# A change to a kernel

A Trainium2 kernel in Tile for eight cores. Each change is traced through the code before it is run; then its result is given, and at the end why.

## The inputs

From the reference program:

~~~python
kernel_name = 'mk_seq_postln_d1_jaxref_r2_3c4de4'
_drawn_inputs = setup_float32
def setup_float32(seed: int=0):
    np.random.seed(seed)
    _w = jnp.asarray
    def _L0_attn_setup():
        import jax, jax.numpy as jnp
        import numpy as np
        B, S, D_IN, D_H = (8, 1024, 512, 512)
        LR = 0.01
        key = jax.random.key(0)
        ks = jax.random.split(key, 6)
        return {'in_seq': jax.random.normal(ks[0], (B, S, D_IN), jnp.float32), 'theta_K': jax.random.normal(ks[1], (D_H, D_IN), jnp.float32) * 0.02, 'theta_V': jax.random.normal(ks[2], (D_H, D_IN), jnp.float32) * 0.02, 'theta_Q': jax.random.normal(ks[3], (D_H, D_IN), jnp.float32) * 0.02, 'W0': jax.random.normal(ks[4], (D_H, D_H), jnp.float32) * 0.02, 'b0': jnp.zeros((D_H,), jnp.float32)}
    _L0_attn_in = _L0_attn_setup()
    def _L0_ffn_setup():
        import jax, jax.numpy as jnp
        import numpy as np
        E = 8
        K = 2
        key = jax.random.key(0)
        ks = jax.random.split(key, 8)
        B, T, d = (4, 1024, 512)
        h = 4 * d // E
        s = 0.02
        X = jax.random.normal(ks[0], (B, T, d), jnp.float32)
        routing_W = jax.random.normal(ks[1], (E, d), jnp.float32) * s
        expert_bias = jnp.zeros((E,), jnp.float32)
        sW1 = jax.random.normal(ks[2], (d, h), jnp.float32) * s
        sb1 = jnp.zeros((h,), jnp.float32)
        sW2 = jax.random.normal(ks[3], (h, d), jnp.float32) * s
        sb2 = jnp.zeros((d,), jnp.float32)
        rW1 = jax.random.normal(ks[4], (E, d, h), jnp.float32) * s
        rb1 = jnp.zeros((E, h), jnp.float32)
        rW2 = jax.random.normal(ks[5], (E, h, d), jnp.float32) * s
        rb2 = jnp.zeros((E, d), jnp.float32)
        return dict(X=X, routing_W=routing_W, expert_bias=expert_bias, sW1=sW1, sb1=sb1, sW2=sW2, sb2=sb2, rW1=rW1, rb1=rb1, rW2=rW2, rb2=rb2)
    _L0_ffn_in = _L0_ffn_setup()
    _d = {'L0_attn_in_seq': _L0_attn_in['in_seq'], 'L0_attn_theta_K': _L0_attn_in['theta_K'], 'L0_attn_theta_V': _L0_attn_in['theta_V'], 'L0_attn_theta_Q': _L0_attn_in['theta_Q'], 'L0_attn_W0': _L0_attn_in['W0'], 'L0_attn_b0': _L0_attn_in['b0'], 'L0_ffn_routing_W': _L0_ffn_in['routing_W'], 'L0_ffn_expert_bias': _L0_ffn_in['expert_bias'], 'L0_ffn_sW1': _L0_ffn_in['sW1'], 'L0_ffn_sb1': _L0_ffn_in['sb1'], 'L0_ffn_sW2': _L0_ffn_in['sW2'], 'L0_ffn_sb2': _L0_ffn_in['sb2'], 'L0_ffn_rW1': _L0_ffn_in['rW1'], 'L0_ffn_rb1': _L0_ffn_in['rb1'], 'L0_ffn_rW2': _L0_ffn_in['rW2'], 'L0_ffn_rb2': _L0_ffn_in['rb2']}
    _x0 = _d['L0_attn_in_seq']
    _d['L0_attn_in_seq'] = jax.random.normal(jax.random.fold_in(jax.random.key(0), 1), (2, 4096, 512), dtype=_x0.dtype)
    del _x0
    return _d
def setup_float32(seed=0):
    import zlib
    import numpy as np
    out = dict(_drawn_inputs(seed))
    spreads = {'L0_attn_b0': (0.0, 0.1),
     'L0_ffn_expert_bias': (0.0, 0.1),
     'L0_ffn_sb1': (0.0, 0.506),
     'L0_ffn_sb2': (0.0, 0.1),
     'L0_ffn_rb1': (0.0, 0.324),
     'L0_ffn_rb2': (0.0, 0.1)}
    factors = {'L0_attn_theta_K': 3.154, 'L0_attn_theta_V': 3.217}
    for name, (base, spread) in spreads.items():
        noise = np.random.default_rng([zlib.crc32(name.encode()), seed]).standard_normal(out[name].shape)
        drawn = base * np.exp(spread * noise) if base else spread * noise
        out[name] = jnp.asarray(drawn.astype(out[name].dtype))
    for name, factor in factors.items():
        out[name] = (out[name] * factor).astype(out[name].dtype)
    return out
def setup_inputs():
    return {k: jnp.asarray(v).astype(jnp.bfloat16) for k, v in setup_float32(0).items()}
~~~

## The kernel

This version passes the check below. Lines that stand in the diff are not repeated here, as marked.

~~~python
import concourse.bass as bass
import concourse.tile as tile
from concourse import mybir
from concourse.libnrt import PhysicalAddress, get_dma_mask_from_physical, logical_to_physical_core_id
BF = mybir.dt.bfloat16
F32 = mybir.dt.float32
U32 = mybir.dt.uint32
ALU = mybir.AluOpType
ACT = mybir.ActivationFunctionType
P = 128
NB = 8
T = NB * P
D = 512
KC = 4
H = 256
E = 8
BETA = 0.01 * 2.0 / D
EPS = 1e-5
GROUPS = [list(range(8))]
SF = KC * 513 + 8
AF = 2 * KC * P + P
def input_shard_spec():
    seg = ("core_b", "hbm")
    return {
        "L0_attn_in_seq": ("core_a", seg, None),
        "L0_attn_theta_V": (seg, None),
        "L0_attn_W0": (seg, None),
        "L0_attn_b0": (seg,),
    }
NARM = 512
def _target(arm, rank):
    lg = arm.logical - arm.logical % 8 + rank
    ph = logical_to_physical_core_id(lg, arm.node_id_4, trn_type="TRN2")
    return ph, PhysicalAddress.from_phys(ph, node_id=arm.node_id_4)
def _engines(arm, ph):
    return [e for e in range(16) if get_dma_mask_from_physical(arm.pa.phys, ph) >> e & 1]
def _mask(engines):
    return sum(1 << e for e in engines)
def kernel(tc, ins, outs):
    nc = tc.nc
# ... lines 41 to 53 stand in the diff
                nc.scalar.activation(dst, src, ACT.Copy, scale=scale, bias=bias or 0.0)
        else:
            if scale is None:
                nc.vector.tensor_copy(dst, src)
            elif bias is None:
# ... lines 59 to 71 stand in the diff
        W1 = const.tile([P, 9, KC, H], BF, name="W1")
        W2 = const.tile([P, 9, 2, D], BF, name="W2")
        b1 = const.tile([P, 18], F32, name="b1")
        b2 = const.tile([16, D], BF, name="b2")
        rWT = const.tile([P, KC, E], BF, name="rWT")
        eb = const.tile([1, E], BF, name="eb")
        ident = const.tile([P, P], BF, name="ident")
        ones = const.tile([P, P], BF, name="ones")
        sAll = const.tile([P, 4, SF], BF, name="sAll")
        rcv = const.tile([P, 4, AF], BF, name="rcv")
        cc = es.enter_context(tc.collective(
            replica_groups=GROUPS, sems=2 + NPIECE,
            shared_outs=[sAll[:], rcv[:]] + [r[:, :, :, :] for r in res_out]))
        def to_group(dst_of, src_of, sem):
            for arm in tc.SwitchCoreId([mybir.EngineType.Pool], n=NARM):
                rank = arm.logical % 8
                for c in range(4):
                    ph, pa = _target(arm, rank - rank % 4 + c)
                    cc.remote_dma(dst_of(rank % 4), src_of(c), remote_sem=sem, pid=pa.pnc, routing_id=pa.rid,
                                  dma_engine_mask=_mask(_engines(arm, ph)))
        wk = es.enter_context(tc.tile_pool(name="wk", bufs=2))
        at = tc.tile_pool(name="attn", bufs=1)
        ap_ = at.__enter__()
        thK = ap_.tile([P, KC, D], BF, name="thK")
        thQ = ap_.tile([P, KC, D], BF, name="thQ")
        thV = ap_.tile([P, D], BF, name="thV")
        W0 = ap_.tile([P, D], BF, name="W0")
        b0 = ap_.tile([1, P], BF, name="b0")
        nhalf = const.tile([P, 1], F32, name="nhalf")
        nc.gpsimd.memset(nhalf[:], -0.5)
        xv = x_in[0].rearrange("(n p) d -> p n d", p=P)
        def ld_x(eng, i):
            eng.dma_start(out=xh[:, i, 0:D], in_=xv[:, i, :])
        ld_x(nc.sync, 0)
        nc.scalar.dma_start(out=thK[:], in_=ins["L0_attn_theta_K"][:, :].rearrange("(c p) d -> p c d", p=P))
        for i in range(1, NB):
            ld_x(nc.sync, i)
        nc.scalar.dma_start(out=W0[:], in_=ins["L0_attn_W0"][:, :])
        nc.scalar.dma_start(out=thV[:], in_=ins["L0_attn_theta_V"][:, :])
        nc.scalar.dma_start(out=b0[:], in_=ins["L0_attn_b0"][None, :])
        nc.sync.dma_start(out=thQ[:], in_=ins["L0_attn_theta_Q"][:, :].rearrange("(c p) d -> p c d", p=P))
        nc.sync.dma_start(out=W1[:, 0:8], in_=ins["L0_ffn_rW1"][:, :, :].rearrange("e (c p) h -> p e c h", p=P))
        nc.sync.dma_start(out=W1[:, 8], in_=ins["L0_ffn_sW1"][:, :].rearrange("(c p) h -> p c h", p=P))
        nc.sync.dma_start(out=W2[:, 0:8], in_=ins["L0_ffn_rW2"][:, :, :].rearrange("e (c p) d -> p e c d", p=P))
        nc.sync.dma_start(out=W2[:, 8], in_=ins["L0_ffn_sW2"][:, :].rearrange("(c p) d -> p c d", p=P))
        nc.sync.dma_start(out=b2[0:8, :], in_=ins["L0_ffn_rb2"][:, :])
        nc.sync.dma_start(out=b2[8:9, :], in_=ins["L0_ffn_sb2"][None, :])
        nc.sync.dma_start(out=eb[:], in_=ins["L0_ffn_expert_bias"][None, :])
        nc.gpsimd.memset(ones[:], 1.0)
# ... lines 121 to 131 stand in the diff
        def transpose_to(dst, srcs):
# ... lines 133 to 147 stand in the diff
            for m in range(KC):
                a = pst()
                for k in range(KC):
# ... lines 151 to 206 stand in the diff
            TT2 = inv.tile([P, NB, P], BF, name="TT2", tag="TT")
            for h in range(2):
                js = range(4 * h, 4 * h + 4)
# ... lines 210 to 247 stand in the diff
            for (c0, c1) in halves:
# ... lines 249 to 255 stand in the diff
                mm(a[:, c:c + 1], lhsT=Kh[:, i, c * P:(c + 1) * P], rhs=Zx[:, i, D:D + 1], start=(i == 0), stop=(i == NB - 1))
        for i in range(NB):
            mm(a[:, 4:5], lhsT=ones[:], rhs=Zx[:, i, D:D + 1], start=(i == 0), stop=(i == NB - 1))
# ... lines 259 to 329 stand in the diff
            nc.vector.bn_stats(stt[:], y)
            nc.vector.bn_aggr(mv[:, 0:2], stt[:])
            nc.vector.tensor_scalar(mv[:, 1:2], mv[:, 1:2], EPS, None, op0=ALU.add)
            nc.gpsimd.tensor_tensor(mv[:, 2:3], mv[:, 1:2], nhalf[:, 0:1], op=ALU.pow)
# ... lines 334 to 341 stand in the diff
            tb = slice(i * P, (i + 1) * P)
# ... lines 343 to 352 stand in the diff
        for i in range(NB):
            attn_out(i)
            if i >= 2:
                attn_T(i - 2)
        b1r = wk.tile([18, P], BF, name="b1r", bufs=1)
        nc.sync.dma_start(out=b1r[0:16, :], in_=ins["L0_ffn_rb1"][:, :].rearrange("e (c p) -> (e c) p", p=P))
        nc.sync.dma_start(out=b1r[16:18, :], in_=ins["L0_ffn_sb1"][:].rearrange("(c p) -> c p", p=P))
        rWr = wk.tile([E, D], BF, name="rWr", bufs=1)
        nc.sync.dma_start(out=rWr[:], in_=ins["L0_ffn_routing_W"][:, :])
        t = pst((P, 18), BF)
        nc.tensor.transpose(t[:], b1r[:], ident[0:18, 0:18])
        nc.vector.tensor_copy(b1[:], t[:])
        t = pst((P, KC, E), BF)
        for k in range(KC):
            nc.tensor.transpose(t[:, k, :], rWr[:, k * P:(k + 1) * P], ident[0:E, 0:E])
        nc.vector.tensor_copy(rWT[:], t[:])
        inv_p.__exit__(None, None, None)
        at.__exit__(None, None, None)
        fp = es.enter_context(tc.tile_pool(name="ffn", bufs=1))
        gate = fp.tile([P, NB, E], F32, name="gate")
        mask = fp.tile([P, NB, E], F32, name="mask")
        cmb = fp.tile([P, NB, 16], BF, name="cmb")
        cT = fp.tile([16, T], BF, name="cT")
        cbc = fp.tile([P, E, T], BF, name="cbc")
        res = fp.tile([P, NB, D], BF, name="res")
        iota8 = fp.tile([P, E], F32, name="iota8")
        nc.gpsimd.iota(iota8[:], pattern=[[1, E]], base=0, channel_multiplier=0, allow_small_or_imprecise_dtypes=True)
        nc.gpsimd.memset(cmb[:], 0.0)
        nc.gpsimd.memset(cmb[:, :, 8:9], 1.0)
        hs = [fp.tile([P, 18, 512], BF, name="hs%d" % n) for n in range(2)]
        def gate_h(n, e, m):
            q = 2 * e + m
            nc.vector.tensor_tensor(hs[n][:, q, :], hs[n][:, q, :], cbc[:, e, n * 512:(n + 1) * 512], op=ALU.mult)
        def ffn1(n, e, gated=True):
            for m in range(2):
                a = pst()
                for k in range(KC):
                    mm(a[:], lhsT=W1[:, e, k, m * P:(m + 1) * P], rhs=x2T[:, k, n * 512:(n + 1) * 512],
                       start=(k == 0), stop=(k == KC - 1))
                q = 2 * e + m
                nc.scalar.activation(hs[n][:, q, :], a[:], ACT.Silu, bias=b1[:, q:q + 1])
                if e < 8 and gated:
                    gate_h(n, e, m)
        def routing(blocks):
            i0, i1 = blocks[0], blocks[-1] + 1
            a = pst((P, len(blocks), E))
            for i in blocks:
                tb = slice(i * P, (i + 1) * P)
                for k in range(KC):
                    mm(a[:, i - i0, :], lhsT=x2T[:, k, tb], rhs=rWT[:, k, :], start=(k == 0), stop=False)
                mm(a[:, i - i0, :], lhsT=ones[0:1, :], rhs=eb[:], start=False, stop=True)
            nc.vector.tensor_copy(L[:, i0:i1, :], a[:])
            for i in blocks:
                m8 = wk.tile([P, 8], F32, name="m8", tag="m8")
                i8 = wk.tile([P, 8], U32, name="i8", tag="i8")
                f8 = wk.tile([P, 8], F32, name="f8", tag="f8")
                nc.vector.max(m8[:], L[:, i, :])
                nc.vector.max_index(i8[:], m8[:], L[:, i, :])
                nc.vector.tensor_copy(f8[:], i8[:])
                nc.vector.tensor_scalar(mask[:, i, :], iota8[:], f8[:, 0:1], None, op0=ALU.is_equal)
                nc.vector.scalar_tensor_tensor(out=mask[:, i, :], in0=iota8[:], scalar=f8[:, 1:2], in1=mask[:, i, :],
                                               op0=ALU.is_equal, op1=ALU.add)
        def combine_T():
            for h in range(2):
                t = pst((16, 4, P), BF)
                for q in range(4):
                    nc.tensor.transpose(t[:, q, :], cmb[:, 4 * h + q, :], ident[:])
                nc.vector.tensor_copy(cT[:, h * 512:(h + 1) * 512], t[:].rearrange("p a b -> p (a b)"))
            cdr = nc.dram_tensor("cdr", [E, T], BF)
            for h in range(2):
                nc.sync.dma_start(out=cdr[:, h * 512:(h + 1) * 512], in_=cT[0:E, h * 512:(h + 1) * 512])
                nc.sync.dma_start(out=cbc[:, :, h * 512:(h + 1) * 512],
                                  in_=cdr[:, h * 512:(h + 1) * 512].partition_broadcast(P))
        ov = out[:, :, :].rearrange("b s d -> (b s) d").rearrange("(r n p) d -> r n p d", r=8, p=P)
# ... lines 427 to 433 stand in the diff
                    cc.wait_inc(sem, 3 * 16 + 4 * 8, acquire=[res_out[q][:, :, :, :]])
                    nc.sync.dma_start(out=ov[1:8, q * BP:(q + 1) * BP], in_=res_out[q][:, :, :, :])
                else:
                    ph, pa = _target(arm, 0)
                    cc.remote_dma(res_out[q][rank - 1].rearrange("n p d -> p n d"), src, remote_sem=sem,
                                  pid=pa.pnc, routing_id=pa.rid, dma_engine_mask=_mask(_engines(arm, ph)))
        def ffn2(i):
            n = i // 4
            a = pst()
            o = (i - 4 * n) * P
            for q in [16, 17] + list(range(16)):
                mm(a[:], lhsT=hs[n][:, q, o:o + P], rhs=W2[:, q // 2, q % 2, :], start=(q == 16), stop=False)
            mm(a[:], lhsT=cT[0:9, i * P:(i + 1) * P], rhs=b2[0:9, :], start=False, stop=True)
            y = wk.tile([P, D], F32, name="y", tag="y", bufs=3)
            nc.vector.tensor_tensor(y[:], a[:], x2[:, i, :], op=ALU.add)
            layernorm(res[:, i, :], y[:])
        routing([0, 1, 2, 3])
        attn_T(6)
        ffn1(0, 8)
        attn_T(7)
        routing([4, 5, 6, 7])
        nc.scalar.activation(gate[:], L[:], ACT.Softplus)
        nc.scalar.activation(gate[:], gate[:], ACT.Sqrt)
        nc.vector.tensor_tensor(cmb[:, :, 0:8], gate[:], mask[:], op=ALU.mult)
        ffn1(0, 0, False)
        ffn1(0, 1, False)
        combine_T()
        for e in range(2):
            for m in range(2):
                gate_h(0, e, m)
        for e in range(2, 8):
            ffn1(0, e)
        ffn1(1, 8)
        for i in range(4):
            ffn2(i)
            if i % BP == BP - 1:
                send(i // BP)
        for e in range(8):
            ffn1(1, e)
        for i in range(4, 8):
            ffn2(i)
            if i % BP == BP - 1:
                send(i // BP)
        man.close()
~~~

## The check

Each version is built for the chip and then run in the instruction-level simulator with its race detector on. The run must end, and the outputs must be finite and agree with the reference within bounds. A version can fail by a data race, a semaphore race, a deadlock, NaN or inf, wrong values, a read of memory that it has not written, or a refusal by the build. The simulator fills memory that was never written with NaN and refuses most reads of bytes that still belong to an earlier tile. Tile gives a tile its slot at its first write; tiles of one tag take their slots in the order in which the code first writes them, while other ready work may be reordered; a deadlock over slots is found when the kernel is built. The race detector takes semaphore waits and drains, with what follows from them, as order. Queue order serves between TensorE's matmuls and transposes, except in the row-tile case below; on another engine it does not order a compute instruction's write after an earlier compute instruction's read, whatever the distance. It also counts as data races, when nothing orders them, two engines on one PSUM bank and 32-partition quadrant, reads included; two matmuls from different row tiles of one tiling mode into one bank and quadrant; and two Pool instructions in which different Q7 cores both read or both write the same 16 partitions, the cores being counted from each operand's start partition. A wait on an engine's compute instruction covers its earlier compute instructions. Most reads of SBUF or PSUM bytes last written under another tensor's name are refused, padding included.

## Change 1, to the kernel above

~~~diff
--- before.py
+++ after.py
@@ -41,13 +41,17 @@
     out = outs[0]
     mm = nc.tensor.matmul
     x_in = ins["L0_attn_in_seq"]
-    NPIECE = 4
+    NPIECE = 8
     BP = NB // NPIECE
     res_out = [nc.dram_tensor("res_all%d" % q, [7, BP, P, D], BF) for q in range(NPIECE)]
-    flip = [0]
-    def evac(dst, src, scale=None, bias=None):
-        flip[0] ^= 1
-        if flip[0]:
+    import contextlib
+    from collections import deque
+    load = {"A": 0.0, "D": 0.0}
+    def evac(dst, src, scale=None, bias=None, eng=None, us=0.5):
+        if eng is None:
+            eng = "A" if load["A"] <= load["D"] else "D"
+        load[eng] += us * (1.0 if eng == "A" else 1.3)
+        if eng == "A":
             if scale is None:
                 nc.scalar.copy(dst, src)
             else:
@@ -59,13 +63,38 @@
                 nc.vector.tensor_scalar(dst, src, scale, None, op0=ALU.mult)
             else:
                 nc.vector.tensor_scalar(dst, src, scale, bias, op0=ALU.mult, op1=ALU.add)
-    import contextlib
+    class Filler:
+        def __init__(self):
+            self.q = deque()
+        def add(self, name, gen):
+            self.q.append((name, gen))
+        def run(self, us):
+            while self.q and us > 0:
+                try:
+                    us -= next(self.q[0][1])
+                except StopIteration:
+                    self.q.popleft()
+        def need(self, name):
+            while any(n == name for n, _ in self.q):
+                self.run(0.01)
+        def drain(self):
+            while self.q:
+                self.run(1.0)
+    fill = Filler()
     es = contextlib.ExitStack()
     with es:
         const = es.enter_context(tc.tile_pool(name="const", bufs=1))
-        ps = es.enter_context(tc.tile_pool(name="ps", bufs=8, space=bass.MemoryType.PSUM))
+        ps = es.enter_context(tc.tile_pool(name="ps", bufs=5, space=bass.MemoryType.PSUM))
+        fil_p = tc.tile_pool(name="psf", bufs=3, space=bass.MemoryType.PSUM)
+        psf = [fil_p.__enter__()]
+        man = es.enter_context(contextlib.ExitStack())
+        man.enter_context(tc.manual_schedule(engines={mybir.EngineType.PE}))
         def pst(shape=(P, 512), dt=F32):
             return ps.tile(list(shape), dt, name="acc", tag="acc")
+        def psfill(shape=(P, 512), dt=F32):
+            if psf[0] is None:
+                return pst(shape, dt)
+            return psf[0].tile(list(shape), dt, name="fil", tag="fil")
         xh = const.tile([P, NB, D + 1], BF, name="xh")
         x2 = const.tile([P, NB, D], BF, name="x2")
         x2T = const.tile([P, KC, T], BF, name="x2T")
@@ -121,11 +150,11 @@
         nc.gpsimd.memset(xh[:, :, D:D + 1], 1.0)
         nc.gpsimd.affine_select(out=ident[:], in_=ones[:], pattern=[[-1, P]], compare_op=ALU.is_equal,
                                 fill=0.0, base=0, channel_multiplier=1)
-        maskS = ap_.tile([P, P], F32, name="maskS")
+        maskS = ap_.tile([P, 4, P], F32, name="maskS")
         maskP = ap_.tile([P, P], F32, name="maskP")
         nc.gpsimd.memset(maskS[:], -BETA)
         nc.gpsimd.memset(maskP[:], BETA)
-        nc.gpsimd.affine_select(out=maskS[:], in_=maskS[:], pattern=[[1, P]], compare_op=ALU.is_gt,
+        nc.gpsimd.affine_select(out=maskS[:], in_=maskS[:], pattern=[[0, 4], [1, P]], compare_op=ALU.is_gt,
                                 fill=0.0, base=0, channel_multiplier=-1)
         nc.gpsimd.affine_select(out=maskP[:], in_=maskP[:], pattern=[[1, P]], compare_op=ALU.is_ge,
                                 fill=0.0, base=0, channel_multiplier=-1)
@@ -133,15 +162,23 @@
             t = pst((P, len(srcs), P), BF)
             for k, s in enumerate(srcs):
                 nc.tensor.transpose(t[:, k, :], s, ident[:])
-            evac(dst, t[:])
-        xT = ap_.tile([P, KC, T], BF, name="xT")
+            evac(dst, t[:], us=0.35)
+        def transpose_fill(dst, srcs):
+            t = psfill((P, len(srcs), P), BF)
+            for k, s in enumerate(srcs):
+                nc.tensor.transpose(t[:, k, :], s, ident[:])
+                if k < len(srcs) - 1:
+                    yield 0.07
+            evac(dst, t[:], us=0.35)
+            yield 0.07
+        xT = ap_.tile([P, KC, T], BF, name="xT", tag="xT")
         thKT = ap_.tile([P, KC, D], BF, name="thKT", tag="thT")
         for i in range(NB):
             transpose_to(xT[:, :, i * P:(i + 1) * P], [xh[:, i, k * P:(k + 1) * P] for k in range(KC)])
             if i == 1:
                 for c in range(KC):
                     transpose_to(thKT[:, :, c * P:(c + 1) * P], [thK[:, c, k * P:(k + 1) * P] for k in range(KC)])
-        KT = ap_.tile([P, KC, T], BF, name="KT")
+        KT = ap_.tile([P, KC, T], BF, name="KT", tag="KT")
         Kh = ap_.tile([P, NB, D + 1], BF, name="Kh", tag="Kh")
         nc.gpsimd.memset(Kh[:, :, D:D + 1], 1.0)
         for n in range(2):
@@ -151,56 +188,111 @@
                     mm(a[:], lhsT=thKT[:, k, m * P:(m + 1) * P], rhs=xT[:, k, n * 512:(n + 1) * 512],
                        start=(k == 0), stop=(k == KC - 1))
                 evac(KT[:, m, n * 512:(n + 1) * 512], a[:])
+        ident4 = ap_.tile([P, 4, P], BF, name="ident4")
+        nident = ap_.tile([P, P], BF, name="nident")
+        for q in range(4):
+            nc.gpsimd.tensor_copy(ident4[:, q, :], ident[:])
+        nc.gpsimd.tensor_scalar(nident[:], ident[:], -1.0, None, op0=ALU.mult)
+        AT = ap_.tile([P, 36 * P], BF, name="AT", tag="AT")
+        PT = ap_.tile([P, 36 * P], BF, name="PT")
+        QT = ap_.tile([P, KC, T], BF, name="QT")
+        thQT = ap_.tile([P, KC, D], BF, name="thQT", tag="thT")
+        Zx = ap_.tile([P, NB, D + 1], BF, name="Zx")
+        PZT = ap_.tile([P, KC, T], BF, name="PZT", tag="AT")
+        wcol = ap_.tile([P, NB], F32, name="wcol")
         w0T = ap_.tile([P, KC, P], BF, name="w0T")
-        thVT = ap_.tile([P, KC, P], BF, name="thVT")
-        transpose_to(w0T[:], [W0[:, k * P:(k + 1) * P] for k in range(KC)])
-        transpose_to(thVT[:], [thV[:, k * P:(k + 1) * P] for k in range(KC)])
-        Est = ap_.tile([P, KC, P], F32, name="Est")
-        Wst = ap_.tile([P, KC, P], F32, name="Wst")
-        bst = ap_.tile([P, P], F32, name="bst")
-        a = pst((P, KC, P))
-        for c in range(KC):
-            for k in range(KC):
-                mm(a[:, c, :], lhsT=thK[:, k, c * P:(c + 1) * P], rhs=w0T[:, k, :], start=(k == 0), stop=(k == KC - 1))
-        nc.vector.tensor_tensor(Est[:], thVT[:], a[:], op=ALU.subtract)
-        nc.vector.tensor_copy(Wst[:], w0T[:])
-        a = pst((P, P))
-        mm(a[:], lhsT=ones[0:1, :], rhs=b0[:], start=True, stop=True)
-        nc.vector.tensor_copy(bst[:], a[:])
-        AT = ap_.tile([P, 36 * P], BF, name="AT", tag="AT")
         def tri(t, j, t0, w):
             o = (NB * j - j * (j - 1) // 2) * P + t0 - j * P
             return t[:, o:o + w]
-        def tri_scores(dst, lT, rT, scale, mask):
-            for j in range(NB):
-                t0 = j * P
-                a = pst((P, P))
-                for k in range(KC):
-                    mm(a[:], lhsT=lT[:, k, t0:t0 + P], rhs=rT[:, k, t0:t0 + P], start=(k == 0), stop=(k == KC - 1))
-                nc.vector.scalar_tensor_tensor(out=tri(dst, j, t0, P), in0=a[:], scalar=1.0, in1=mask[:],
-                                               op0=ALU.add, op1=ALU.mult)
+        def f_off(dst, lT, rT, scale, j, t0, w):
+            a = psfill((P, w))
+            for k in range(KC):
+                mm(a[:], lhsT=lT[:, k, j * P:(j + 1) * P], rhs=rT[:, k, t0:t0 + w], start=(k == 0), stop=(k == KC - 1))
+                if k < KC - 1:
+                    yield 0.25 * w / 512
+            evac(tri(dst, j, t0, w), a[:], scale, scale, us=0.45 * w / 512 + 0.05)
+            yield 0.25 * w / 512
+        def offs(name, dst, lT, rT, scale):
             for j in range(NB):
                 t0 = (j + 1) * P
                 while t0 < T:
                     w = min(512, T - t0)
-                    a = pst((P, w))
-                    for k in range(KC):
-                        mm(a[:], lhsT=lT[:, k, j * P:(j + 1) * P], rhs=rT[:, k, t0:t0 + w],
-                           start=(k == 0), stop=(k == KC - 1))
-                    evac(tri(dst, j, t0, w), a[:], scale, scale)
+                    fill.add("%s%d" % (name, j), f_off(dst, lT, rT, scale, j, t0, w))
                     t0 += w
-        tri_scores(AT, KT, KT, -BETA, maskS)
+        def f_qt(n, m):
+            a = psfill()
+            for k in range(KC):
+                mm(a[:], lhsT=thQT[:, k, m * P:(m + 1) * P], rhs=xT[:, k, n * 512:(n + 1) * 512],
+                   start=(k == 0), stop=(k == KC - 1))
+                if k < KC - 1:
+                    yield 0.25
+            evac(QT[:, m, n * 512:(n + 1) * 512], a[:])
+            yield 0.25
+        def f_qdiag(j):
+            t0 = j * P
+            a = psfill((P, P))
+            for k in range(KC):
+                mm(a[:], lhsT=KT[:, k, t0:t0 + P], rhs=QT[:, k, t0:t0 + P], start=(k == 0), stop=(k == KC - 1))
+                if k < KC - 1:
+                    yield 0.07
+            nc.vector.scalar_tensor_tensor(out=tri(PT, j, t0, P), in0=a[:], scalar=1.0, in1=maskP[:],
+                                           op0=ALU.add, op1=ALU.mult)
+            load["D"] += 0.25
+            yield 0.07
+        def f_pz(n, m):
+            smax = 4 * (n + 1)
+            a = psfill()
+            for s in range(smax):
+                o = max(0, s * P - n * 512)
+                mm(a[:, o:512], lhsT=Zx[:, s, m * P:(m + 1) * P], rhs=tri(PT, s, n * 512 + o, 512 - o),
+                   start=(s == 0), stop=(s == smax - 1))
+                if s < smax - 1:
+                    yield 0.25 * (512 - o) / 512
+            evac(PZT[:, m, n * 512:(n + 1) * 512], a[:])
+            yield 0.1
+        def f_w():
+            a = psfill((P, NB))
+            for i in range(NB):
+                for s in range(i + 1):
+                    mm(a[:, i:i + 1], lhsT=tri(PT, s, i * P, P), rhs=Zx[:, s, D:D + 1], start=(s == 0), stop=(s == i))
+                    if s < i:
+                        yield 0.06
+                if i < NB - 1:
+                    yield 0.06
+            nc.vector.tensor_scalar(wcol[:], a[:], -1.0, 1.0, op0=ALU.mult, op1=ALU.add)
+            yield 0.06
+        offs("kk", AT, KT, KT, -BETA)
+        for i in range(NB):
+            fill.add("kn", transpose_fill(Kh[:, i, 0:D].rearrange("p (c q) -> p c q", c=KC),
+                                          [KT[:, k, i * P:(i + 1) * P] for k in range(KC)]))
+        fill.add("w0", transpose_fill(w0T[:], [W0[:, k * P:(k + 1) * P] for k in range(KC)]))
+        for c in range(KC):
+            fill.add("thq", transpose_fill(thQT[:, :, c * P:(c + 1) * P], [thQ[:, c, k * P:(k + 1) * P] for k in range(KC)]))
+        for n in range(2):
+            for m in range(KC):
+                fill.add("qt", f_qt(n, m))
+        for j in range(NB):
+            fill.add("qd", f_qdiag(j))
+        offs("qk", PT, KT, QT, BETA)
         inv_p = tc.tile_pool(name="inv", bufs=2)
         inv = inv_p.__enter__()
-        TT = None
         NT = inv.tile([P, NB, P], BF, name="NT", tag="NT")
         Nn = inv.tile([P, NB, P], BF, name="Nn", tag="Nn")
         TT = inv.tile([P, NB, P], BF, name="TT", tag="TT")
-        for j in range(NB):
-            nc.gpsimd.tensor_copy(NT[:, j, :], tri(AT, j, j * P, P))
-            nc.vector.tensor_tensor(TT[:, j, :], tri(AT, j, j * P, P), ident[:], op=ALU.add)
         for h in range(2):
-            transpose_to(Nn[:, 4 * h:4 * h + 4, :], [tri(AT, j, j * P, P) for j in range(4 * h, 4 * h + 4)])
+            a = pst((P, 4, P))
+            for q in range(4):
+                t0 = (4 * h + q) * P
+                for k in range(KC):
+                    mm(a[:, q, :], lhsT=KT[:, k, t0:t0 + P], rhs=KT[:, k, t0:t0 + P], start=(k == 0), stop=(k == KC - 1))
+            hs4 = slice(4 * h, 4 * h + 4)
+            nc.vector.scalar_tensor_tensor(out=NT[:, hs4, :], in0=a[:], scalar=1.0, in1=maskS[:], op0=ALU.add, op1=ALU.mult)
+        fill.run(0.6)
+        for h in range(2):
+            hs4 = slice(4 * h, 4 * h + 4)
+            transpose_to(Nn[:, hs4, :], [NT[:, j, :] for j in range(4 * h, 4 * h + 4)])
+            nc.vector.tensor_tensor(TT[:, hs4, :], NT[:, hs4, :], ident4[:], op=ALU.add)
+            fill.run(0.3)
         for lev in range(6):
             NT2 = inv.tile([P, NB, P], BF, name="NT2", tag="NT")
             Nn2 = inv.tile([P, NB, P], BF, name="Nn2", tag="Nn")
@@ -210,38 +302,67 @@
                 a = pst((P, 4, P))
                 for q, j in enumerate(js):
                     mm(a[:, q, :], lhsT=NT[:, j, :], rhs=Nn[:, j, :], start=True, stop=True)
-                evac(Nn2[:, 4 * h:4 * h + 4, :], a[:])
+                evac(Nn2[:, 4 * h:4 * h + 4, :], a[:], eng="A")
                 if lev < 5:
                     a = pst((P, 4, P))
                     for q, j in enumerate(js):
                         mm(a[:, q, :], lhsT=Nn[:, j, :], rhs=NT[:, j, :], start=True, stop=True)
                     evac(NT2[:, 4 * h:4 * h + 4, :], a[:])
+                fill.run(0.25)
             for h in range(2):
                 js = range(4 * h, 4 * h + 4)
                 a = pst((P, 4, P))
                 for q, j in enumerate(js):
                     mm(a[:, q, :], lhsT=Nn2[:, j, :], rhs=TT[:, j, :], start=True, stop=True)
                 nc.vector.tensor_tensor(TT2[:, 4 * h:4 * h + 4, :], a[:], TT[:, 4 * h:4 * h + 4, :], op=ALU.add)
+                load["D"] += 0.6
+                fill.run(0.25)
             NT, Nn, TT = NT2, Nn2, TT2
-        Zx = ap_.tile([P, NB, D + 1], BF, name="Zx")
         halves = [(0, 256), (256, 513)]
+        accs = {}
+        def z_pre(i):
+            for h, (c0, c1) in enumerate(halves):
+                a = accs[i, h] = pst((P, c1 - c0))
+                for j in range(i - 1):
+                    mm(a[:], lhsT=tri(AT, j, i * P, P), rhs=Zx[:, j, c0:c1], start=(j == 0), stop=False)
+                    yield 0.13
         for i in range(NB):
-            for (c0, c1) in halves:
+            if i > 0:
+                fill.need("kk%d" % (i - 1))
+            pre = z_pre(i + 1) if i + 1 < NB else iter(())
+            rs = []
+            for h, (c0, c1) in enumerate(halves):
                 if i == 0:
-                    rhs = xh[:, 0, c0:c1]
-                else:
-                    a = pst((P, c1 - c0))
-                    for j in range(i):
-                        mm(a[:], lhsT=tri(AT, j, i * P, P), rhs=Zx[:, j, c0:c1], start=(j == 0), stop=(j == i - 1))
-                    r = inv.tile([P, 257], BF, name="r", tag="r", bufs=4)
-                    nc.vector.tensor_tensor(r[:, 0:c1 - c0], a[:], xh[:, i, c0:c1], op=ALU.add)
-                    rhs = r[:, 0:c1 - c0]
+                    rs.append(xh[:, 0, c0:c1])
+                    continue
+                if i == 1:
+                    accs[i, h] = pst((P, c1 - c0))
+                a = accs[i, h]
+                mm(a[:], lhsT=tri(AT, i - 1, i * P, P), rhs=Zx[:, i - 1, c0:c1], start=(i == 1), stop=True)
+                r = inv.tile([P, 257], BF, name="r", tag="r", bufs=4)
+                nc.vector.tensor_tensor(r[:, 0:c1 - c0], a[:], xh[:, i, c0:c1], op=ALU.add)
+                rs.append(r[:, 0:c1 - c0])
+            def gap(us):
+                for _ in range(8):
+                    if us <= 0:
+                        return
+                    c = next(pre, None)
+                    if c is None:
+                        break
+                    us -= c
+                fill.run(us)
+            if i > 0:
+                gap(0.45)
+            for h, (c0, c1) in enumerate(halves):
                 a2 = pst((P, c1 - c0))
-                mm(a2[:], lhsT=TT[:, i, :], rhs=rhs, start=True, stop=True)
+                mm(a2[:], lhsT=TT[:, i, :], rhs=rs[h], start=True, stop=True)
                 nc.scalar.copy(Zx[:, i, c0:c1], a2[:])
-        for i in range(NB):
-            transpose_to(Kh[:, i, 0:D].rearrange("p (c q) -> p c q", c=KC),
-                         [KT[:, k, i * P:(i + 1) * P] for k in range(KC)])
+                load["A"] += 0.3
+                load["D"] += 0.35
+            gap(0.35)
+            for _ in pre:
+                pass
+        fill.need("kn")
         sS = ap_.tile([P, SF], BF, name="sS")
         nc.gpsimd.memset(sS[:, KC * 513:], 0.0)
         for c in range(KC):
@@ -249,7 +370,7 @@
                 a = pst((P, c1 - c0))
                 for i in range(NB):
                     mm(a[:], lhsT=Zx[:, i, c * P:(c + 1) * P], rhs=Kh[:, i, c0:c1], start=(i == 0), stop=(i == NB - 1))
-                evac(sS[:, c * 513 + c0:c * 513 + c1], a[:], BETA)
+                evac(sS[:, c * 513 + c0:c * 513 + c1], a[:], BETA, us=0.3)
         a = pst((P, 8))
         for c in range(KC):
             for i in range(NB):
@@ -259,71 +380,85 @@
         nc.vector.tensor_scalar(sS[:, KC * 513:KC * 513 + 5], a[:, 0:5], BETA, None, op0=ALU.mult)
         to_group(lambda r: sAll[:, r, :], lambda c: sS[:], cc.sems[0])
         cc.wait_inc(cc.sems[0], 64, acquire=[sAll[:]], expected_ns=7000)
+        for n in range(2):
+            for m in range(KC):
+                fill.add("pz", f_pz(n, m))
+        fill.add("w", f_w())
+        fill.run(3.0)
+        fill.need("w0")
+        psf[0] = None
+        fil_p.__exit__(None, None, None)
+        st_p = tc.tile_pool(name="pstate", bufs=1, space=bass.MemoryType.PSUM)
+        pss = st_p.__enter__()
+        Ep = pss.tile([P, KC, P], F32, name="Ep")
+        Wp = pss.tile([P, KC, P], F32, name="Wp")
+        bp = pss.tile([P, P], F32, name="bp")
+        nw0T = inv.tile([P, KC, P], BF, name="nw0T", bufs=1)
+        nc.gpsimd.tensor_scalar(nw0T[:], w0T[:], -1.0, None, op0=ALU.mult)
+        for c in range(KC):
+            mm(Ep[:, c, :], lhsT=thV[:, c * P:(c + 1) * P], rhs=ident[:], start=True, stop=False)
+            for k in range(KC):
+                mm(Ep[:, c, :], lhsT=thK[:, k, c * P:(c + 1) * P], rhs=nw0T[:, k, :], start=False, stop=(k == KC - 1))
+        for c in range(KC):
+            mm(Wp[:, c, :], lhsT=W0[:, c * P:(c + 1) * P], rhs=ident[:], start=True, stop=True)
+        mm(bp[:], lhsT=ones[0:1, :], rhs=b0[:], start=True, stop=True)
         sMy = sAll
         snd = ap_.tile([P, 4, AF], BF, name="snd", tag="Kh")
+        s1f = inv.tile([P, 3, 8], F32, name="s1f", bufs=1)
+        Dg = inv.tile([P, 3, 5, P], BF, name="Dg", bufs=1)
         for j in range(4):
             Wb = snd[:, j, 0:512].rearrange("p (c q) -> p c q", c=KC)
             Eb = snd[:, j, 512:1024].rearrange("p (c q) -> p c q", c=KC)
-            nc.vector.tensor_copy(Eb, Est[:])
-            nc.scalar.copy(Wb, Wst[:])
-            nc.vector.tensor_copy(snd[:, j, 1024:1152], bst[:])
+            bb = snd[:, j, 1024:1152]
+            nc.scalar.copy(Eb[:, 0:2, :], Ep[:, 0:2, :])
+            nc.vector.tensor_copy(Eb[:, 2:4, :], Ep[:, 2:4, :])
+            nc.vector.tensor_copy(bb, bp[:])
+            nc.scalar.copy(Wb, Wp[:])
+            if j == 0:
+                fill.run(4.5)
             if j < 3:
-                a = pst((P, KC, P))
+                nc.vector.tensor_scalar(s1f[:, j, 0:5], sMy[:, j, KC * 513:KC * 513 + 5], -1.0, None, op0=ALU.mult)
+                for c in range(5):
+                    nc.gpsimd.tensor_scalar(Dg[:, j, c, :], ident[:], s1f[:, j, c:c + 1], None, op0=ALU.mult)
+                fill.run(0.4)
+                Bn = inv.tile([P, KC, P], BF, name="Bn", tag="Bn")
+                for h in range(2):
+                    a = pst((P, 2, P))
+                    for q in range(2):
+                        c = 2 * h + q
+                        for k in range(KC):
+                            mm(a[:, q, :], lhsT=sMy[:, j, k * 513 + c * P:k * 513 + (c + 1) * P], rhs=Eb[:, k, :],
+                               start=(k == 0), stop=False)
+                        mm(a[:, q, :], lhsT=Dg[:, j, c, :], rhs=bb, start=False, stop=True)
+                    if h == 0:
+                        nc.scalar.activation(Bn[:, 0:2, :], a[:], ACT.Copy, scale=-1.0)
+                    else:
+                        nc.vector.tensor_scalar(Bn[:, 2:4, :], a[:], -1.0, None, op0=ALU.mult)
+                for k in range(KC):
+                    mm(bp[:], lhsT=sMy[:, j, k * 513 + 512:k * 513 + 513].to_broadcast([P, P]), rhs=Eb[:, k, :],
+                       start=False, stop=False, skip_group_check=True)
+                mm(bp[:], lhsT=Dg[:, j, 4, :], rhs=bb, start=False, stop=True, skip_group_check=True)
+                fill.run(0.3)
                 for c in range(KC):
                     for k in range(KC):
-                        mm(a[:, c, :], lhsT=sMy[:, j, k * 513 + c * P:k * 513 + (c + 1) * P], rhs=Eb[:, k, :],
-                           start=(k == 0), stop=(k == KC - 1))
-                ab = pst((P, P))
-                for k in range(KC):
-                    mm(ab[:], lhsT=sMy[:, j, k * 513 + 512:k * 513 + 513].to_broadcast([P, P]), rhs=Eb[:, k, :],
-                       start=(k == 0), stop=(k == KC - 1))
-                s1f = inv.tile([P, 8], F32, name="s1f", tag="s1f")
-                nc.vector.tensor_scalar(s1f[:, 0:5], sMy[:, j, KC * 513:KC * 513 + 5], -1.0, None, op0=ALU.mult)
-                Bm = inv.tile([P, KC, P], F32, name="Bm", tag="Bm")
-                Bb = inv.tile([P, KC, P], BF, name="Bb", tag="Bb")
-                for c in range(KC):
-                    nc.vector.scalar_tensor_tensor(out=Bm[:, c, :], in0=bst[:], scalar=s1f[:, c:c + 1], in1=a[:, c, :],
-                                                   op0=ALU.mult, op1=ALU.add)
-                nc.scalar.copy(Bb[:], Bm[:])
-                a = pst((P, KC, P))
-                for c in range(KC):
-                    for k in range(KC):
-                        mm(a[:, c, :], lhsT=thK[:, k, c * P:(c + 1) * P], rhs=Bb[:, k, :], start=(k == 0), stop=(k == KC - 1))
-                nc.vector.tensor_tensor(Est[:], Est[:], a[:], op=ALU.subtract)
-                nc.gpsimd.tensor_tensor(Wst[:], Wst[:], Bm[:], op=ALU.add)
-                nc.vector.scalar_tensor_tensor(out=ab[:], in0=bst[:], scalar=s1f[:, 4:5], in1=ab[:], op0=ALU.mult, op1=ALU.add)
-                nc.vector.tensor_tensor(bst[:], bst[:], ab[:], op=ALU.add)
+                        mm(Ep[:, c, :], lhsT=thK[:, k, c * P:(c + 1) * P], rhs=Bn[:, k, :], start=False, stop=(k == KC - 1),
+                           skip_group_check=True)
+                mm(Wp[:], lhsT=nident[:], rhs=Bn[:], start=False, stop=True, skip_group_check=True)
         to_group(lambda r: rcv[:, r, :], lambda c: snd[:, c, :], cc.sems[1])
         cc.wait_inc(cc.sems[1], 64, acquire=[rcv[:]], expected_ns=4500)
         st = rcv
-        thQT = ap_.tile([P, KC, D], BF, name="thQT", tag="thT")
-        for c in range(KC):
-            transpose_to(thQT[:, :, c * P:(c + 1) * P], [thQ[:, c, k * P:(k + 1) * P] for k in range(KC)])
-        QT = ap_.tile([P, KC, T], BF, name="QT")
-        for n in range(2):
-            for m in range(KC):
-                a = pst()
-                for k in range(KC):
-                    mm(a[:], lhsT=thQT[:, k, m * P:(m + 1) * P], rhs=xT[:, k, n * 512:(n + 1) * 512],
-                       start=(k == 0), stop=(k == KC - 1))
-                evac(QT[:, m, n * 512:(n + 1) * 512], a[:])
-        PT = ap_.tile([P, 36 * P], BF, name="PT")
-        tri_scores(PT, KT, QT, BETA, maskP)
-        PZT = ap_.tile([P, KC, T], BF, name="PZT", tag="AT")
-        wrow = ap_.tile([1, T], BF, name="wrow")
-        for n in range(2):
-            smax = 4 * (n + 1)
-            for m in range(KC + 1):
-                lo, hi = (m * P, (m + 1) * P) if m < KC else (D, D + 1)
-                a = pst((hi - lo, 512))
-                for s in range(smax):
-                    o = max(0, s * P - n * 512)
-                    mm(a[:, o:512], lhsT=Zx[:, s, lo:hi], rhs=tri(PT, s, n * 512 + o, 512 - o),
-                       start=(s == 0), stop=(s == smax - 1))
-                if m < KC:
-                    evac(PZT[:, m, n * 512:(n + 1) * 512], a[:])
-                else:
-                    nc.scalar.activation(wrow[:, n * 512:(n + 1) * 512], a[:], ACT.Copy, scale=-1.0, bias=1.0)
+        st_p.__exit__(None, None, None)
+        fill.drain()
+        xbs = [ap_.tile([P, 4, D], F32, name="xb%d" % h, tag=("xT", "KT")[h]) for h in range(2)]
+        for i in range(NB):
+            xbv = xbs[i // 4][:, i % 4, :].rearrange("p (c q) -> p c q", c=KC)
+            if i < 3:
+                nc.vector.scalar_tensor_tensor(out=xbv, in0=st[:, :, 1024:1152], scalar=wcol[:, i:i + 1],
+                                               in1=xh[:, i, 0:D].rearrange("p (c q) -> p c q", c=KC),
+                                               op0=ALU.mult, op1=ALU.add)
+            else:
+                nc.scalar.activation(xbv, st[:, :, 1024:1152], ACT.Copy, scale=wcol[:, i:i + 1])
+                nc.gpsimd.tensor_tensor(xbs[i // 4][:, i % 4, :], xbs[i // 4][:, i % 4, :], xh[:, i, 0:D], op=ALU.add)
         def layernorm(dst, y):
             stt = wk.tile([P, 6], F32, name="stt", tag="stt", bufs=4)
             mv = wk.tile([P, 4], F32, name="mv", tag="mv", bufs=4)
@@ -334,8 +469,6 @@
             nc.vector.scalar_tensor_tensor(out=mv[:, 3:4], in0=mv[:, 0:1], scalar=-1.0, in1=mv[:, 2:3],
                                            op0=ALU.mult, op1=ALU.mult)
             nc.scalar.activation(dst, y, ACT.Identity, bias=mv[:, 3:4], scale=mv[:, 2:3])
-        man = es.enter_context(contextlib.ExitStack())
-        man.enter_context(tc.manual_schedule(engines={mybir.EngineType.PE}))
         L = wk.tile([P, NB, E], F32, name="L", bufs=1)
         def attn_out(i):
             a = pst()
@@ -343,10 +476,9 @@
             for k in range(KC):
                 mm(a[:], lhsT=QT[:, k, tb], rhs=st[:, :, k * P:(k + 1) * P], start=(k == 0), stop=False)
             for k in range(KC):
-                mm(a[:], lhsT=PZT[:, k, tb], rhs=st[:, :, 512 + k * P:512 + (k + 1) * P], start=False, stop=False)
-            mm(a[:], lhsT=wrow[:, tb], rhs=st[0:1, :, 1024:1152], start=False, stop=True)
+                mm(a[:], lhsT=PZT[:, k, tb], rhs=st[:, :, 512 + k * P:512 + (k + 1) * P], start=False, stop=(k == KC - 1))
             y = wk.tile([P, D], F32, name="y", tag="y", bufs=3)
-            nc.vector.tensor_tensor(y[:], a[:], xh[:, i, 0:D], op=ALU.add)
+            nc.vector.tensor_tensor(y[:], a[:], xbs[i // 4][:, i % 4, :], op=ALU.add)
             layernorm(x2[:, i, :], y[:])
         def attn_T(i):
             transpose_to(x2T[:, :, i * P:(i + 1) * P], [x2[:, i, k * P:(k + 1) * P] for k in range(KC)])
@@ -427,7 +559,7 @@
         def send(q):
             sem = cc.sems[2 + q]
             src = res[:, q * BP:(q + 1) * BP, :]
-            nc.sync.dma_start(out=ov[0, q * BP:(q + 1) * BP].rearrange("n p d -> p n d"), in_=src)
+            nc.scalar.dma_start(out=ov[0, q * BP:(q + 1) * BP].rearrange("n p d -> p n d"), in_=src)
             for arm in tc.SwitchCoreId([mybir.EngineType.Pool, mybir.EngineType.SP], n=NARM):
                 rank = arm.logical % 8
                 if rank == 0:
~~~

### Trace

1. Hunks in order.
 - `NPIECE` 4→8, so `BP`=1; semaphores become 10; `res_out` becomes eight [7,1,128,512].
 - `evac` balances by a load estimate.
 - `Filler` queues generators; PSUM splits into `ps` (5 banks, tag `acc`) and `psf` (3, tag `fil`); manual PE order now covers the whole kernel.
 - `maskS` becomes [P,4,P]; `transpose_fill` is added; xT and KT get tags.
 - KK, Kh, Q and P work becomes fillers; diagonal blocks go straight to NT.
 - The Z loop uses prefetching `z_pre` and `gap`.
 - The state moves into PSUM tiles Ep, Wp, bp of a new pool `pstate`; `psf` is closed before it.
 - `wrow` becomes `wcol`/`xbs`; PZT becomes fillers; the local output DMA moves to the Act queue.

2. Piece counts. `3 * 16 + 4 * 8` appears beside `BP`, but each of seven senders still issues one remote DMA per piece and semaphore. A smaller piece changes bytes, not the number of DMAs. `i % BP == BP - 1` with BP=1 is 0==0, so `send(i)` runs for 0..7 on sems 2..9, and `2 + NPIECE`=10 covers them. This closes.

3. New operands. `maskS` pattern `[[0, 4], [1, P]]` gives value q−p in each of four copies, the old strict mask. NT=(a+1)*mask has one PSUM input and one SBUF input. `ident4`, `nident`, `Dg` and `nw0T` are Pool operations on SBUF only. `xbs` is [4,512] fp32 = 8192 bytes, the same as xT and KT at 4*1024*2 bytes, and `fill.drain()` comes before, so the last readers of xT and KT are already in the program. These close.

4. z_pre. For i=1 the tile made by `z_pre(1)` is never written, since `range(0)` is empty; `accs[i, h] = pst(...)` makes another, and the first takes no slot. For i=2, `z_pre(3)` runs j=0 for h=0 with start, j=1, then h=1 likewise; the last `mm` with `start=(i == 1)` adds AT block i−1. Live `acc` tiles: two accumulators for i+1, two a2 tiles, and the two of i, which the r adds release. In slot order: accs(i+1,h0), accs(i+1,h1), a2, a2, next pair; five slots suffice, because a2 is freed by a scalar copy that waits on nothing later. The needed AT row is forced by `fill.need("kk%d" % (i - 1))`. No fault.

5. Closing of `psf`. Question: can a filler be suspended with an open `fil` tile at `fil_p.__exit__`? `run` stops at any yield, so the position has to be counted.
 - Costs: a kk piece is 4 yields of .25*w/512; kn, w0, thq have 4 yields of .07 each; qt 4 of .25.
 - `run(0.6)`: 3 yields of kk0's 512 piece. Two `run(0.3)`: the fourth, then 3 of .1875.
 - Levels: 24 calls of `run(0.25)`. Call 1 finishes kk0 and takes one yield of kk1; calls 2–4 finish kk1's 512; 5–6 its 256; 7–10 kk2's 512; 11 its 128; 12–15 kk3; 16–17 kk4; 18–19 kk5; 20 kk6; 21–24 one kn each (.28 against .25). Four kn are done.

6. Continuing through the Z loop.
 - i=0: `gap(0.35)` gives 5 yields: kn4 done, one of kn5.
 - i=1: two pre yields leave .19, so 3 yields end kn5; the next gap gives 5: kn6, one of kn7.
 - i=2: four pre yields use .45; the second gap finds pre empty, 5 yields: kn7 ends, two of w0.
 - i=3: six pre yields, .09 left, two yields: w0 ends.
 - i=4 to 6: pre consumes everything.
 - i=7: pre is empty; .45 gives 7 yields and .35 gives 5: twelve of thq's sixteen.
 - `fill.need("kn")` does nothing.
 - `fill.run(3.0)`: four thq yields leave 2.72; eleven qt yields of .25 make 2.75. So qt0 and qt1 are finished and qt2 has issued k=0,1,2. Its k=3 matmul and its `evac` are not issued.
 - `fill.need("w0")` finds nothing queued and does not move qt2.

7. What follows. qt2 holds a `fil` tile from `a = psfill()`; setting `psf[0] = None` only affects later tiles. `fil_p.__exit__` closes the pool with that tile unfinished, and `pstate` asks for three banks while `ps` holds five of eight. Ep is [4,128] fp32 = 2048 bytes, one bank; Wp is one; bp, padded, is one. The three therefore need precisely the three `fil` banks, qt2's included.
 The write of the state tile on that bank must await the release of qt2's tile, which depends on all its accessors. The remaining accessors appear only in `fill.run(4.5)` at j=0, after `Ep`, `Wp` and `bp` have all been written. PE is under `manual_schedule`, so k=3 stands behind those writes in its order. The state write waits for qt2's evac, the evac for k=3, and k=3 for the state write: a cycle. Whether the builder instead objects to use of a tile of a closed pool cannot be read from the printed lines.

8. Written-bits in the state tiles. `mm(Wp[:, c, :], ..., start=True, stop=True)` runs for c=0..3 in one bank. The Trainium skill's PSUM page says that a first matmul clears the bits of the whole 2 KiB bank on the quadrants written, so after c=3 only columns 384–511 have set bits. `mm(Wp[:], lhsT=nident[:], ..., start=False)` at j=0 then overwrites columns 0–383 with −Bn, and W0 is lost there. Ep is the same: the start of c=1..3 clears earlier bits, so the first `start=False` update overwrites c=0..2. snd[:,0] is copied before and is right; j=1..3 are wrong. W0's term is about 0.2 against x of order one (.45*.02*√512), far from rounding. bp has one start and survives. So even without the cycle the values would be wrong.

9. The rest, briefly. `layernorm` is unchanged. wcol columns share a bank, each group complete before the next begins; completed data stays. `xbs` for i≥3 uses a scalar pointer scale, then a Pool add on SBUF. PZT takes tag AT; its fillers come after the last AT read in z. Nothing earlier appears here.

10. Weighing. Two faults stand: the slot cycle from qt2 left open across the pool change, which the build would meet, and the cleared written-bits, which would give finite wrong numbers only in a run. The cycle is fixed by deterministic counting and comes first. The forecast is a deadlock at build; wrong values are the second possibility should the pool exit be treated otherwise.

Verdict before the run: it deadlocks (chance of passing: 4 in 100).

### Result

The version deadlocked.

~~~text
concourse.bass_interp.DeadlockException: Deadlock detected!
Core 0, ins I-3057, BassTilePoolBoundary (release boundary of pool psf) from kernel.py::390 deadlocked waiting for instruction I-3098, InstMatmult from kernel.py::225 to complete in instruction I-3057
Core 0, ins I-3057, BassTilePoolBoundary (release boundary of pool psf) from kernel.py::390 deadlocked waiting for instruction I-3099, InstTensorCopy from kernel.py::61 to complete in instruction I-3057
Core 0, ins I-3058, BassTilePoolBoundary (alloc boundary of pool pstate) from kernel.py::392 deadlocked waiting for instruction I-3057, BassTilePoolBoundary (release boundary of pool psf) from kernel.py::390 to complete in instruction I-3058
Core 0, ins I-3066, InstMatmult from kernel.py::399 deadlocked waiting for instruction I-3058, BassTilePoolBoundary (alloc boundary of pool pstate) from kernel.py::392 to complete in instruction I-3066
Core 0, ins I-3067, InstMatmult from kernel.py::401 deadlocked waiting for instruction I-3058, BassTilePoolBoundary (alloc boundary of pool pstate) from kernel.py::392 to complete in instruction I-3067
Core 0, ins I-3067, InstMatmult from kernel.py::401 deadlocked waiting for instruction I-3066, InstMatmult from kernel.py::399 to start in instruction I-3067
Core 0, ins I-3068, InstMatmult from kernel.py::401 deadlocked waiting for instruction I-3058, BassTilePoolBoundary (alloc boundary of pool pstate) from kernel.py::392 to complete in instruction I-3068
Core 0, ins I-3068, InstMatmult from kernel.py::401 deadlocked waiting for instruction I-3067, InstMatmult from kernel.py::401 to start in instruction I-3068
Core 0, ins I-3069, InstMatmult from kernel.py::401 deadlocked waiting for instruc
~~~

## Trying a fix

Step 7 found it: the release boundary I-3057 of psf at line 390 waits for qt2's last matmul I-3098 (line 225) and its copy I-3099, which manual PE order keeps behind the state matmuls I-3066 onward, held by pstate's boundary I-3058. Step 8's cleared bits in Ep and Wp need mending too.

~~~diff
--- before.py
+++ after.py
@@ -387,4 +387,6 @@
         fill.run(3.0)
         fill.need("w0")
+        for _ in fill.q.popleft()[1]:
+            pass
         psf[0] = None
         fil_p.__exit__(None, None, None)
@@ -396,10 +398,12 @@
         nw0T = inv.tile([P, KC, P], BF, name="nw0T", bufs=1)
         nc.gpsimd.tensor_scalar(nw0T[:], w0T[:], -1.0, None, op0=ALU.mult)
+        thVT = inv.tile([P, KC, P], BF, name="thVT", bufs=1)
+        transpose_to(thVT[:], [thV[:, k * P:(k + 1) * P] for k in range(KC)])
+        mm(Ep[:], lhsT=ident[:], rhs=thVT[:], start=True, stop=True)
         for c in range(KC):
-            mm(Ep[:, c, :], lhsT=thV[:, c * P:(c + 1) * P], rhs=ident[:], start=True, stop=False)
             for k in range(KC):
-                mm(Ep[:, c, :], lhsT=thK[:, k, c * P:(c + 1) * P], rhs=nw0T[:, k, :], start=False, stop=(k == KC - 1))
-        for c in range(KC):
-            mm(Wp[:, c, :], lhsT=W0[:, c * P:(c + 1) * P], rhs=ident[:], start=True, stop=True)
+                mm(Ep[:, c, :], lhsT=thK[:, k, c * P:(c + 1) * P], rhs=nw0T[:, k, :], start=False, stop=(k == KC - 1),
+                   skip_group_check=True)
+        mm(Wp[:], lhsT=ident[:], rhs=w0T[:], start=True, stop=True)
         mm(bp[:], lhsT=ones[0:1, :], rhs=b0[:], start=True, stop=True)
         sMy = sAll
~~~

The head filler, qt2, now issues its last matmul and evac before psf closes, so no psf tile is left open; later fillers draw from ps. One full-width start sets every written-bit of Ep and of Wp, so later updates add. thVT costs 1 KiB per partition; the printed tiles come to about 198 KiB of roughly 208. Remaining risks are slots of acc while a filler is suspended, and bf16 rounding of the state steps. Passing is likelier than not. Chance of passing: 76 in 100.

The patched version passed the check.

The run confirms that finishing `qt2` before psf closes removes the deadlock, and that the kernel then passes the check; the patched version was not run on a chip. The patch cures the fault. It moves `qt2`'s last matmul and `evac` ahead of the state matmuls and adds `thVT` with its transposes and copy; the PSUM state stays. No run tested the Ep and Wp hunk alone, so its need rests on the written-bit rule.

## Why change 1 failed

A pool's release waits for every remaining access to its tiles, and with PE under `manual_schedule` a PE access written after the next pool's matmuls stays behind them, and so does what depends on it. The first half comes from the message, the second from the code's order. Before the change one pool `ps` held all eight banks until the end, and no PSUM pool was closed and followed by another. For the second fault, the Trainium skill's PSUM page gives the rule: each `start=True` clears the written-bits of the whole bank on the quadrants written, and a later `start=False` overwrites where they are clear.

On a chip. The build stops while the instructions are being ordered, so no program exists and nothing reaches a chip.

The trace in hindsight. Step 4's slot order is false for i=4 to 6: the four yields of 0.13 in `gap(0.45)` reach only the h=0 accumulator of i+1, so both `a2` tiles are first written before the h=1 accumulator. The patched version keeps that code and passes, so this slip did no harm.

Steps 5 to 7 decided the forecast: their count of yields recounts exactly, and the message's one matmul and one copy agree with it. Step 7 spoke of the write "on that bank"; the message shows the wait at the pool boundary, so the first Ep matmul is held whichever bank `qt2` has. That settles its open doubt about a closed pool: the release waits for the tile's remaining accessors.

The patched version does not have step 8's second fault: one full-width `start=True` each for `Ep` and `Wp` sets every column's bit. The wrong values that step 8 predicts were not run.

To carry over. Where suspended generators issue matmuls in a fixed PE order, count the yields up to each PSUM pool exit: a tile still owing a matmul there holds the pool's release, and the next pool's matmuls can stand ahead of it. When several column groups of one bank are later accumulated into, let only the first matmul into that bank and quadrant have `start=True`.
